# A change to a kernel

A Trainium2 kernel in raw Bass. Each change is traced through the code before it is run; then its result is given, and at the end why.

## The inputs

From the reference program:

~~~python
kernel_name = 'mk_prb_d1_jaxref_r8_756402'
_drawn_inputs = setup_inputs
def setup_inputs(seed: int=0):
    np.random.seed(seed)
    _w = jnp.asarray
    def _L0_attn_setup():
        import jax, jax.numpy as jnp
        import numpy as np
        HEADS = 16
        KV_HEADS = 8
        DIMS = 64
        IN_DIMS = 128
        B, S = (2, 256)
        def rope(x):
            seq_len, dim = (x.shape[-2], x.shape[-1])
            thetas = 1.0 / 1250 ** (jnp.arange(0, dim, 2) / dim)
            ang = jnp.arange(1, seq_len + 1)[:, None] * thetas[None, :]
            cos, sin = (jnp.cos(ang), jnp.sin(ang))
            xe, xo = (x[..., ::2], x[..., 1::2])
            real = xe * cos - xo * sin
            imag = xe * sin + xo * cos
            return jnp.stack([real, imag], axis=-1).reshape(x.shape)
        key = jax.random.key(seed)
        k1, k2, k3, k4, k5 = jax.random.split(key, 5)
        q = jax.random.normal(k1, (B, S, IN_DIMS), dtype=jnp.float32)
        sd = 1.0 / np.sqrt(IN_DIMS)
        Wq = jax.random.normal(k2, (IN_DIMS, HEADS * DIMS), dtype=jnp.float32) * sd
        Wk = jax.random.normal(k3, (IN_DIMS, KV_HEADS * DIMS), dtype=jnp.float32) * sd
        Wv = jax.random.normal(k4, (IN_DIMS, KV_HEADS * DIMS), dtype=jnp.float32) * sd
        Wo = jax.random.normal(k5, (HEADS * DIMS, IN_DIMS), dtype=jnp.float32) / np.sqrt(HEADS * DIMS)
        return {'q': q, 'Wq': Wq, 'Wk': Wk, 'Wv': Wv, 'Wo': Wo}
    _L0_attn_in = _L0_attn_setup()
    def _L0_ffn_setup():
        import jax, jax.numpy as jnp
        import numpy as np
        DIM = 128
        HIDDEN = 384
        SCALE = 1.0 / 127.0
        def _dequant(w_int, dtype):
            return w_int.astype(dtype) * jnp.asarray(SCALE, dtype)
        key = jax.random.key(seed)
        k_x, k_g, k_u, k_d = jax.random.split(key, 4)
        x = jax.random.normal(k_x, (4, 256, DIM), dtype=jnp.float32)
        w_gate = jax.random.randint(k_g, (HIDDEN, DIM), -127, 128, dtype=jnp.int32)
        w_up = jax.random.randint(k_u, (HIDDEN, DIM), -127, 128, dtype=jnp.int32)
        w_down = jax.random.randint(k_d, (DIM, HIDDEN), -127, 128, dtype=jnp.int32)
        return {'x': x, 'w_gate': w_gate, 'w_up': w_up, 'w_down': w_down}
    _L0_ffn_in = _L0_ffn_setup()
    _d = {'L0_attn_q': _L0_attn_in['q'], 'L0_attn_Wq': _L0_attn_in['Wq'], 'L0_attn_Wk': _L0_attn_in['Wk'], 'L0_attn_Wv': _L0_attn_in['Wv'], 'L0_attn_Wo': _L0_attn_in['Wo'], 'L0_ffn_w_gate': _L0_ffn_in['w_gate'], 'L0_ffn_w_up': _L0_ffn_in['w_up'], 'L0_ffn_w_down': _L0_ffn_in['w_down']}
    _x0 = _d['L0_attn_q']
    _d['L0_attn_q'] = jax.random.normal(jax.random.fold_in(jax.random.key(seed), 1), (4, 1024, 128), dtype=_x0.dtype)
    del _x0
    return _d
def setup_inputs(seed=0):
    import zlib
    import numpy as np
    out = dict(_drawn_inputs(seed))
    spreads = {}
    factors = {'L0_attn_Wq': 8.0, 'L0_attn_Wk': 8.0, 'L0_attn_Wv': 8.0, 'L0_attn_Wo': 8.0}
    for name, (base, spread) in spreads.items():
        noise = np.random.default_rng([zlib.crc32(name.encode()), seed]).standard_normal(out[name].shape)
        drawn = base * np.exp(spread * noise) if base else spread * noise
        out[name] = jnp.asarray(drawn.astype(out[name].dtype))
    for name, factor in factors.items():
        out[name] = (out[name] * factor).astype(out[name].dtype)
    return out
~~~

## The kernel

This version passes the check below. Parts that the changes do not touch are left out, as marked.

~~~python
import numpy as np
import concourse.bass as bass
from concourse import mybir
from contextlib import ExitStack
B, S, D = 4, 1024, 128
HEADS, DIMS = 16, 64
E = DIMS // 2
HG = 4
G = HEADS // HG
STEPS = B * G
UNITS = 2 * STEPS
HALF = S // 2
KT = S // 128
QT = HALF // 128
HID = 384
HT = HID // 128
NT = B * S // 128
SPLIT_K = 3 * E
SCORE_K = SPLIT_K + 2
RING = 4
EPS = 1e-5
# ... lines 22 to 27 stand in the diff
def build(nc, x, tables, w_qkv, wo_even, wo_odd, w_gu, w_down, ident_in, out):
    F32, F32R, I32 = mybir.dt.float32, mybir.dt.float32r, mybir.dt.int32
    ALU, ACT, AX = mybir.AluOpType, mybir.ActivationFunctionType, mybir.AxisListType
    NW = w_qkv.shape[2]
    NB = NW // 128
    xT_dram = nc.dram_tensor("xT_scratch", (128, 2, B * S), F32, kind="Internal").ap()
    w_dram = nc.dram_tensor("w_scratch", (128, G, 2, NW), F32, kind="Internal").ap()
    y_dram = nc.dram_tensor("y_scratch", (128, NT, D), F32, kind="Internal").ap()
    ctx = ExitStack()
    with ctx:
        def keep(name, shape, dt=F32, scope=ctx):
            return scope.enter_context(nc.sbuf_tensor(name, shape, dt))
        def sem(name):
            return ctx.enter_context(nc.semaphore(name))
        ident = keep("ident", [128, 128])
        ones = keep("ones", [128, E])
        w_stage = keep("w_stage", [128, 2, NB, 128], F32R)
        x_stage = keep("x_stage", [128, 2, S], F32R)
        table = keep("table", [128, 2, 4, HALF])
        rope = keep("rope", [128, 4, HALF])
        qk_stage = keep("qk_stage", [128, 4, 2, HALF], F32R)
        v_stage = keep("v_stage", [128, KT, 128])
        v_sb = [keep(f"v{n}", [128, KT, 128]) for n in range(2)]
        wo_sum = keep("wo_sum", [128, G, D])
        wo_stage = [keep(f"wo_stage{n}", [128, D]) for n in range(2)]
        row_max = keep("row_max", [128, TILES])
        max_hl = keep("max_hl", [128, 2, TILES])
        max_rows = keep("max_rows", [2 * TILES, 128])
        o_raw = keep("o_raw", [128, HALF])
        den = keep("den", [128, HALF])
        den_inv = keep("den_inv", [128, QT, HG])
        y_part = keep("y_part", [128, HALF])
        o_norm = keep("o_norm", [128, HALF])
        y_acc = keep("y_acc", [128, KT, D])
        wgu = keep("wgu", [128, 2, 2 * HT, 128], F32R)
# ... lines 63 to 107 stand in the diff
            sem("max_hi"), sem("max_lo"), sem("maxT_ready"), sem("maxT_read"))
        score_ready, prob_ready, pv_done, pair_done, sum_done, den_ready = (sem("score_ready"),
            sem("prob_ready"), sem("pv_done"), sem("pair_done"), sem("sum_done"), sem("den_ready"))
        o_read, den_read, denT_ready, inv_done, inv_spread, inv_ready = (sem("o_read"), sem("den_read"),
            sem("denT_ready"), sem("inv_done"), sem("inv_spread"), sem("inv_ready"))
        o_done, y_ready, y_read, y_added = sem("o_done"), sem("y_ready"), sem("y_read"), sem("y_added")
        block = ctx.enter_context(nc.Block())
        def at_least(eng, s, n):
            if isinstance(n, int) and n <= 0:
                return
            eng.wait_ge(s, n)
        def is_first(u):
            return isinstance(u, int) and u == 0
        def pairs_of_steps(eng, body):
            body(0, False)
            with eng.Fori(1, STEPS // 2 - 1) as i:
                body(i, False)
            body(STEPS // 2 - 1, True)
        def is_second(u):
            return isinstance(u, int) and u <= 1
        def capped(n, most):
# ... lines 129 to 151 stand in the diff
                sp.dma_start(x_stage[:].bitcast(F32), xT_dram[:, :, bass.ds(b * S, S)]).then_inc(wx_in, 16)
            def load_tables(g):
                sp.dma_start(table[:].rearrange("p t c q -> p (t c q)"),
                             tables[bass.ds(g, 1)].rearrange("g p t c q -> p (g t c q)")).then_inc(table_in, 16)
            def pack_half(n, t):
                for h in range(HG):
                    for r, parts in enumerate((slice(0, 3, 2), slice(0, 4, 3), slice(1, 3))):
                        sp.dma_start(qk_pack[n][r * E:(r + 1) * E, :, t, h, :].bitcast(F32),
                                     qk_stage[h * E:(h + 1) * E, parts, t, :].bitcast(F32)).then_inc(packed, 16)
                sp.dma_start(v_sb[n][:, t * QT:(t + 1) * QT, :], v_stage[:, t * QT:(t + 1) * QT, :]).then_inc(packed, 16)
            def pack_max(v, n, t):
# ... lines 163 to 190 stand in the diff
            def step(s, b, g, last_pair):
                n = g % 2
                if not (last_pair and n == 1):
                    at_least(sp, pv_done, 16 * s)
                if not last_pair:
                    nxt = g + 2
                    sp.wait_ge(proj_ready, 10 * s + 20)
                    sp.wait_ge(rope_done, 4 * s + 8)
                    load_wx(nxt % G, b + nxt // G)
                    load_tables(nxt % G)
                if not (last_pair and n == 1):
                    sp.wait_ge(lo_done, 4 * s + 6)
                    sp.wait_ge(v_staged, 2 * s + 3)
                    pack_half(1 - n, 0)
                sp.dma_start(wo_stage[n][:], wo_sum[:, g, :]).then_inc(wo_in, 16)
                if not (last_pair and n == 1):
                    sp.wait_ge(v_staged, 2 * s + 4)
                    sp.wait_ge(lo_done, 4 * s + 8)
                    pack_half(1 - n, 1)
                pack_max(2 * s + 1, n, 1)
                if g == 0 and not (isinstance(b, int) and b == 0):
# ... lines 212 to 214 left out
                    sp.dma_start(y_acc[:], y_dram[:, bass.ds(b * KT, KT), :]).then_inc(y_in, 16)
                if not (last_pair and n == 1):
                    pack_max(2 * s + 2, 1 - n, 0)
            def batch(b, last):
                for g in range(G):
                    step(4 * b + g, b, g, last and g >= G - 2)
            batch(0, False)
            with sp.Fori(1, B - 1) as b:
                batch(b, False)
            batch(B - 1, True)
            sp.wait_ge(y_added, UNITS)
            store_out(B - 1)
            sp.wait_ge(out_done, 16 * B)
# ... lines 228 to 256 stand in the diff
                if kt == 0:
                    at_least(pe, o_read, u)
                for h in range(HG):
                    last = mm(bank_o[h * E:(h + 1) * E, :], v_sb[n][:, kt, h * E:(h + 1) * E], prob[:, kt % RING, h, :],
                              start=kt == 0, stop=kt == KT - 1)
                last.then_inc(pv_done, 1)
            def denominators(u, t, z):
                if z == 0:
                    at_least(pe, y_read, u)
                    pe.wait_ge(v_staged, capped(u + 5, UNITS))
                else:
                    pe.wait_ge(sum_done, 5 * u + 5)
                part = prob_sum[:, t] if z == 1 else prob[:, (KT - 1) % RING]
                for h in range(HG):
                    last = mm(bank_m[h * E:(h + 1) * E, :], ones[:], part[:, h, :], start=z == 0, stop=z == 1)
                if z == 1:
                    last.then_inc(den_ready, 1)
            def transpose_den(u):
                pe.wait_ge(den_read, u + 1)
                for j in range(QT):
                    last = nc.tensor.transpose(bank_m[:, j * 128:(j + 1) * 128], den[:, j * 128:(j + 1) * 128], ident[:])
                last.then_inc(denT_ready, 1)
            def transpose_inv(u):
                pe.wait_ge(inv_spread, u + 1)
                for j in range(QT):
                    last = nc.tensor.transpose(bank_m[:, j * 128:(j + 1) * 128], den[:, j * 128:(j + 1) * 128], ident[:])
                last.then_inc(inv_ready, 1)
            def project_out(u, n, s):
                pe.wait_ge(o_done, u + 1)
                pe.wait_ge(wo_in, 16 * (s + 1))
                pe.wait_ge(v_staged, capped(u + 6, UNITS))
# ... lines 288 to 339 stand in the diff
                v, w = u + 1, u + 4
                v_n, v_t = (j, 1) if t == 0 else (1 - j, 0)
                do_max = not (last_pair and j == 1 and t == 1)
                tiles = iter(range(TILES))
                def maxima(count):
                    if do_max:
                        for _ in range(count):
                            max_tile(v, next(tiles), v_n, v_t)
                for kt in range(KT):
                    if kt == 0:
                        pe.wait_ge(max_packed, 16 * u + 16)
                        if do_max:
                            if t == 1:
                                pe.wait_ge(packed, 16 * PACKS * (s + 2))
                    for p in range(HG // 2):
                        for h in (2 * p, 2 * p + 1):
                            at_least(pe, prob_ready, 24 * u + 3 * kt + (-1, 0, 1, 1)[h])
                            mm(bank_s[:, h % 2, :],
                               qk_pack[j][0:SCORE_K, 1, kt // QT, h, (kt % QT) * 128:(kt % QT + 1) * 128],
                               qk_pack[j][0:SCORE_K, 0, t, h, :], start=True, stop=True).then_inc(score_ready, 1)
                        if p == 0:
                            if kt == 0 and do_max:
                                pe.wait_ge(rope_read, capped(4 * u + 14, 4 * UNITS))
                            if kt < 6:
                                maxima(AT_A[kt])
                            elif not last_pair:
                                if kt == 6:
                                    pe.wait_ge(max_read, TILES * (v + 1))
# ... lines 368 to 372 left out
                    if kt == 0 and do_max:
                        pe.wait_ge(rope_read, capped(4 * u + 16, 4 * UNITS))
# ... lines 375 to 411 left out
        def _(act):
            A = nc.scalar.activation
            def round_hi(c, w, t, s):
                act.wait_ge(rope_done, 2 * w + c + 1)
                at_least(act, packed, 16 * PACKS * s)
                nc.scalar.copy(qk_stage[:, 2 * c, t, :], rope[:, 2 * c, :]).then_inc(hi_done, 1)
            def stage_v(w, t, s):
                act.wait_ge(proj_ready, 5 * w + 5)
                at_least(act, packed, 16 * PACKS * s)
                nc.scalar.copy(v_stage[:, t * QT:(t + 1) * QT, :].rearrange("p n d -> p (n d)"), bank_m[:]).then_inc(v_staged, 1)
            def read_maxT(v):
# ... lines 423 to 449 stand in the diff
                nc.scalar.copy(o_raw[:], bank_o[:]).then_inc(o_read, 1)
            def read_den(u):
                act.wait_ge(den_ready, u + 1)
                at_least(act, inv_ready, u)
                nc.scalar.copy(den[:], bank_m[:]).then_inc(den_read, 1)
            def read_y(u):
                act.wait_ge(y_ready, u + 1)
                at_least(act, y_added, u)
                nc.scalar.copy(y_part[:], bank_m[:]).then_inc(y_read, 1)
            def slot(i, j, t, last_pair):
                u, s = 4 * i + 2 * j + t, 2 * i + j
                first = is_first(u)
                staged = not (last_pair and (j, t) != (0, 0))
                for kt in range(KT):
# ... lines 464 to 470 left out
                    for p in range(HG // 2):
                        if p == 0:
                            act.wait_ge(score_ready, 32 * u + 4 * kt + 2)
                            A(prob[:, kt % RING, 0:2, :], bank_s[:], ACT.Exp).then_inc(prob_ready, 1)
                        else:
                            for h in (2, 3):
                                act.wait_ge(score_ready, 32 * u + 4 * kt + h + 1)
                                A(prob[:, kt % RING, h, :], bank_s[:, h % 2, :], ACT.Exp).then_inc(prob_ready, 1)
                        at = (kt, p)
# ... lines 480 to 503 left out
        def _(dve):
            V = nc.vector
            def rotate(w, t, s):
                at_least(dve, lo_done, 2 * w)
                dve.wait_ge(table_in, 16 * (s + 1))
                for c in range(4):
                    dve.wait_ge(proj_ready, 5 * w + c + 1)
                    V.tensor_tensor(rope[:, c, :], scores[:, c, :], table[:, t, c, :], ALU.mult).then_inc(rope_read, 1)
# ... lines 512 to 520 stand in the diff
                at_least(dve, maxT_ready, v)
                V.tensor_copy(max_hl[:, 0, :].bitcast(F32R), row_max[:]).then_inc(max_hi, 1)
# ... lines 523 to 579 stand in the diff
                dve.wait_ge(pv_done, 8 * u + 5)
                V.tensor_tensor(prob[:, 4 % RING], prob[:, 4 % RING], prob[:, 5 % RING], ALU.add).then_inc(pair_done, 1)
            def invert(u):
                dve.wait_ge(denT_ready, u + 1)
                V.reciprocal(den_inv[:], bank_m[:].rearrange("p (j h e) -> p j h e", j=QT, h=HG)[:, :, :, 0]).then_inc(inv_done, 1)
                dve.wait_ge(inv_done, u + 1)
                V.tensor_copy(den[:].rearrange("p (j h e) -> p j h e", j=QT, h=HG),
                              den_inv[:].unsqueeze(3).to_broadcast([128, QT, HG, E])).then_inc(inv_spread, 1)
            def normalise(u):
                dve.wait_ge(inv_ready, u + 1)
                dve.wait_ge(o_read, u + 1)
                at_least(dve, y_ready, u)
                V.tensor_tensor(o_norm[:], o_raw[:], bank_m[:], ALU.mult).then_inc(o_done, 1)
            def slot(i, j, t, last_pair):
# ... lines 594 to 603 left out
                if not is_first(u):
                    normalise(u - 1)
                pair_sum(u)
                if not last_pair:
                    rotate(u + 4, t, 2 * i + j + 2)
# ... lines 609 to 612 left out
            pairs_of_steps(dve, body)
            invert(UNITS - 1)
            normalise(UNITS - 1)
        @block.gpsimd
        def _(pool):
            TT = nc.gpsimd.tensor_tensor
            def split_lo(w, t):
# ... lines 620 to 632 stand in the diff
                at_least(pool, den_ready, u - 1)
                pool.wait_ge(prob_ready, 24 * u + 6)
                TT(prob_sum[:, t], prob[:, 0], prob[:, 1], ALU.add).then_inc(sum_done, 1)
                for n, kt in enumerate((2, 3, 4, 6)):
                    if kt == 4:
                        pool.wait_ge(pair_done, u + 1)
                    else:
                        pool.wait_ge(prob_ready, 24 * u + 3 * kt + 3)
                    pool.wait_ge(sum_done, 5 * u + n + 1)
                    TT(prob_sum[:, t], prob_sum[:, t], prob[:, kt % RING], ALU.add).then_inc(sum_done, 1)
            def add_out(u, t, b):
                pool.wait_ge(y_read, u + 1)
                pool.wait_ge(y_in, 16 * b + 16)
                at_least(pool, y_added, u)
                y = y_acc[:, t * QT:(t + 1) * QT, :].rearrange("p n d -> p (n d)")
                TT(y, y_part[:], y, ALU.add).then_inc(y_added, 1)
# ... lines 649 to 680 left out
def kernel(**inputs):
# ... lines 682 to 687 left out
    cols = [wq[:, 2 * p], wq[:, 2 * p + 1], wk[:, p], wk[:, swapped], wv]
    w_qkv = np.stack([c.reshape(D, G, 128) for c in cols], axis=2).transpose(1, 0, 2, 3).reshape(G, D, 5 * 128)
# ... lines 690 to 707 left out
~~~

## The check

Each version is built for the chip and then run in the instruction-level simulator with its race detector on. The run must end, and the outputs must be finite and agree with the reference within bounds. A version can fail by a data race, a semaphore race, a deadlock, NaN or inf, wrong values, a read of memory that it has not written, or a refusal by the build. The simulator fills memory that was never written with NaN and refuses most reads of bytes that still belong to an earlier tile.

## Change 1, to the kernel above

~~~diff
--- before.py
+++ after.py
@@ -22,6 +22,11 @@
 TILES = HG * QT
 PACKS = 2 * 13
 UNITS_B = UNITS // B
+CHUNKS = B * S // HALF
+FF = CHUNKS * HT
+GROUPS = [slice(0, KT), slice(KT, NT)]
+FIRST_TILE = 7
+PROJECT_AT = {9: 2, 15: 3}
 SCALE = float(np.float32(1.0 / 127.0))
 AT_A = [1, 1, 1, 1, 1, 1]
 AT_B = [2, 2, 2, 2, 2, 0]
@@ -63,45 +68,44 @@
         wdn = keep("wdn", [128, HT, D])
         qk_pack = [None, None]
         with ExitStack() as early:
+            xn = keep("xn", [128, NT, D], F32, early)
+            w_raw = keep("w_raw", [128, G, NB, 128], F32, early)
             wgu_int = keep("wgu_int", [128, 2 * HT, 128], I32, early)
             wdn_int = keep("wdn_int", [128, HT, D], I32, early)
-            wo_e = keep("wo_e", [128, G, D], F32, early)
-            wo_o = keep("wo_o", [128, G, D], F32, early)
-            w_split = keep("w_split", [128, G, 2, NW], F32R, early)
-            wgu_f = keep("wgu_f", [128, 2 * HT, 128], F32, early)
-        qk_pack[0] = keep("qk_pack0", [128, 2, 2, HG, HALF], F32R)
-        with ExitStack() as early:
-            xn = keep("xn", [128, NT, D], F32, early)
-            w_raw = keep("w_raw", [128, G, NW], F32, early)
             stats = keep("stats", [128, NT, 6], F32, early)
             mean_var = keep("mean_var", [128, NT, 2], F32, early)
             rstd = keep("rstd", [128, 4, NT], F32, early)
+        qk_pack[0] = keep("qk_pack0", [128, 2, 2, HG, HALF], F32R)
         with ExitStack() as early:
-            x_ffn = keep("x_ffn", [128, 2, S], F32R, early)
+            w_split = keep("w_split", [128, G, 2, NB, 128], F32R, early)
             hidden = keep("hidden", [128, HT, HALF], F32, early)
-            silu = keep("silu", [128, HALF], F32, early)
-            y_ffn = keep("y_ffn", [128, KT, D], F32, early)
+            silu = keep("silu", [128, 2, HALF], F32, early)
         qk_pack[1] = keep("qk_pack1", [128, 2, 2, HG, HALF], F32R)
         with ExitStack() as early:
-            xT_hl = keep("xT_hl", [128, 2, B * S], F32, early)
+            xT_hl = keep("xT_hl", [128, 2, B * S], F32R, early)
         prob = keep("prob", [128, RING, HG, HALF])
         with ExitStack() as early:
             x_all = keep("x_all", [128, NT, D], F32, early)
         prob_sum = keep("prob_sum", [128, 2, HG, HALF])
+        wgu_f = y_acc[:, 0:2 * HT, :]
+        wo_e = o_norm[:].rearrange("p (g d) -> p g d", g=G)
+        wo_o = den[:].rearrange("p (g d) -> p g d", g=G)
+        y_ffn = [o_raw, y_part, o_norm, den]
         bank_o = ctx.enter_context(nc.psum_tensor("bank_o", [128, 512], F32))
         bank_m = ctx.enter_context(nc.psum_tensor("bank_m", [128, 512], F32))
         bank_s = ctx.enter_context(nc.psum_tensor("bank_s", [128, 2, 512], F32))
         scores = ctx.enter_context(nc.psum_tensor("scores", [128, 4, 512], F32))
-        where = [bank_o, bank_s[:, 0, :], bank_s[:, 1, :], bank_m] + [scores[:, c, :] for c in range(4)]
-        x_in, const_in, w_saved, xT_saved = sem("x_in"), sem("const_in"), sem("w_saved"), sem("xT_saved")
-        wx_in, table_in, xf_in, y_saved, y_in = sem("wx_in"), sem("table_in"), sem("xf_in"), sem("y_saved"), sem("y_in")
+        where = [bank_o, bank_s[:, 0, :], bank_s[:, 1, :]]
+        x0_in, x_in, w_in, ffn_in, wo_loaded = sem("x0_in"), sem("x_in"), sem("w_in"), sem("ffn_in"), sem("wo_loaded")
+        w_saved, xT_saved, wx_in, table_in = sem("w_saved"), sem("xT_saved"), sem("wx_in"), sem("table_in")
+        y_saved, y_in = sem("y_saved"), sem("y_in")
         packed, max_packed, wo_in, out_done = sem("packed"), sem("max_packed"), sem("wo_in"), sem("out_done")
         stats_done, aggr_done, var_done, sqrt_done = sem("stats_done"), sem("aggr_done"), sem("var_done"), sem("sqrt_done")
         newton, xn_done, xT_ready, xT_hi, xT_lo = sem("newton"), sem("xn_done"), sem("xT_ready"), sem("xT_hi"), sem("xT_lo")
         w_hi, w_lo, filled, gu_f, gu_hi, gu_lo, wo_done = (sem("w_hi"), sem("w_lo"), sem("filled"), sem("gu_f"),
                                                           sem("gu_hi"), sem("gu_lo"), sem("wo_done"))
         gate_ready, up_ready, silu_done, hid_done = sem("gate_ready"), sem("up_ready"), sem("silu_done"), sem("hid_done")
-        down_ready, yf_done = sem("down_ready"), sem("yf_done")
+        down_ready, down_read, yf_done, rstd_done = sem("down_ready"), sem("down_read"), sem("yf_done"), sem("rstd_done")
         proj_ready, rope_read, rope_done, hi_done, lo_done, v_staged = (sem("proj_ready"), sem("rope_read"),
             sem("rope_done"), sem("hi_done"), sem("lo_done"), sem("v_staged"))
         max_ready, max_read, max_hi, max_lo, maxT_ready, maxT_read = (sem("max_ready"), sem("max_read"),
@@ -129,23 +133,16 @@
             return min(n, most) if isinstance(n, int) else n
         @block.sync
         def _(sp):
-            for b in range(B):
+            sp.dma_start(x_all[:, 0:KT, :], x[0].rearrange("(n p) d -> p n d", p=128)).then_inc(x0_in, 16)
+            sp.dma_start(ident[:], ident_in).then_inc(w_in, 16)
+            sp.dma_start(w_raw[:].rearrange("p g c m -> p g (c m)"), w_qkv.rearrange("g p n -> p g n")).then_inc(w_in, 16)
+            for b in range(1, B):
                 sp.dma_start(x_all[:, b * KT:(b + 1) * KT, :], x[b].rearrange("(n p) d -> p n d", p=128)).then_inc(x_in, 16)
-            sp.dma_start(ident[:], ident_in).then_inc(const_in, 16)
-            sp.dma_start(w_raw[:], w_qkv.rearrange("g p n -> p g n")).then_inc(const_in, 16)
-            sp.dma_start(wgu_int[:], w_gu).then_inc(const_in, 16)
-            sp.dma_start(wdn_int[:], w_down).then_inc(const_in, 16)
-            sp.dma_start(wo_e[:], wo_even).then_inc(const_in, 16)
-            sp.dma_start(wo_o[:], wo_odd).then_inc(const_in, 16)
             sp.dma_start(table[:], tables[0]).then_inc(table_in, 16)
-            sp.wait_ge(w_hi, G)
-            sp.wait_ge(w_lo, G)
-            sp.dma_start(w_dram, w_split[:].bitcast(F32)).then_inc(w_saved, 16)
-            sp.wait_ge(xT_hi, B * S // 512)
-            sp.wait_ge(xT_lo, B * S // 512)
-            sp.dma_start(xT_dram, xT_hl[:]).then_inc(xT_saved, 16)
-            sp.wait_ge(w_saved, 16)
-            sp.wait_ge(xT_saved, 16)
+            sp.dma_start(wgu_int[:], w_gu).then_inc(ffn_in, 16)
+            sp.dma_start(wdn_int[:], w_down).then_inc(ffn_in, 16)
+            sp.dma_start(wo_e, wo_even).then_inc(wo_loaded, 16)
+            sp.dma_start(wo_o, wo_odd).then_inc(wo_loaded, 16)
             def load_wx(g, b):
                 sp.dma_start(w_stage[:].bitcast(F32).rearrange("p a c m -> p a (c m)"),
                              w_dram[:, bass.ds(g, 1), :, :].rearrange("p g a n -> p (g a) n")).then_inc(wx_in, 16)
@@ -163,28 +160,26 @@
                 sp.wait_ge(maxT_read, v + 1)
                 sp.dma_start(qk_pack[n][SPLIT_K:SCORE_K, 0, t].bitcast(F32).rearrange("r h q -> r (h q)"),
                              max_rows[:]).then_inc(max_packed, 16)
-            load_wx(0, 0)
+            sp.wait_ge(rope_read, 8)
+            load_tables(1)
             sp.wait_ge(lo_done, 4)
             sp.wait_ge(v_staged, 2)
-            load_wx(1, 0)
-            load_tables(1)
-            sp.wait_ge(gu_lo, 1)
-            sp.wait_ge(wo_done, 1)
+            sp.wait_ge(xT_ready, NT // 4)
+            sp.wait_ge(w_hi, G)
+            sp.wait_ge(w_lo, G)
+            sp.wait_ge(gu_f, 2)
             pack_half(0, 0)
             pack_half(0, 1)
-            for b in range(B):
-                at_least(sp, down_ready, 2 * b)
-                if b == 0:
-                    sp.wait_ge(xT_lo, B * S // 512)
-                    sp.wait_ge(xT_ready, B * S // 512)
-                sp.dma_start(x_ffn[:].bitcast(F32), xT_dram[:, :, b * S:(b + 1) * S]).then_inc(xf_in, 16)
-                if b > 0:
-                    sp.wait_ge(yf_done, 2 * b)
-                    sp.dma_start(y_dram[:, (b - 1) * KT:b * KT, :], y_ffn[:]).then_inc(y_saved, 16)
-            sp.wait_ge(yf_done, 2 * B)
-            sp.dma_start(y_dram[:, (B - 1) * KT:B * KT, :], y_ffn[:]).then_inc(y_saved, 16)
-            sp.wait_ge(y_saved, 16 * B)
-            sp.dma_start(y_acc[:], y_dram[:, 0:KT, :]).then_inc(y_in, 16)
+            sp.dma_start(w_dram, w_split[:].rearrange("p g a c m -> p g a (c m)").bitcast(F32)).then_inc(w_saved, 16)
+            sp.wait_ge(xT_hi, NT // 4)
+            sp.wait_ge(xT_lo, NT // 4)
+            sp.dma_start(xT_dram, xT_hl[:].bitcast(F32)).then_inc(xT_saved, 16)
+            for c in range(2, CHUNKS):
+                sp.wait_ge(yf_done, c - 1)
+                sp.dma_start(y_dram[:, c * QT:(c + 1) * QT, :].rearrange("p n d -> p (n d)"), y_ffn[c % 4][:]).then_inc(y_saved, 16)
+            sp.wait_ge(w_saved, 16)
+            sp.wait_ge(xT_saved, 16)
+            sp.wait_ge(y_saved, 16 * (CHUNKS - 2))
             pack_max(0, 0, 0)
             def store_out(b):
                 sp.dma_start(out[bass.ds(b, 1)].rearrange("b (n p) d -> p (b n) d", p=128), y_acc[:]).then_inc(out_done, 16)
@@ -228,29 +223,32 @@
         @block.tensor
         def _(pe):
             mm = nc.tensor.matmul
-            def project(c, w, t, s):
+            def project(c, w, t, s, w_from=w_stage, x_from=x_stage):
                 cols = slice(t * HALF, (t + 1) * HALF)
-                pe.wait_ge(wx_in, 32 * (s + 1))
+                if w_from is w_stage:
+                    pe.wait_ge(wx_in, 32 * (s - 1))
                 at_least(pe, rope_read, 4 * w + c - 3)
                 for n, (a, r) in enumerate(((0, 0), (1, 0), (0, 1))):
-                    last = mm(scores[:, c, :], w_stage[:, a, c, :], x_stage[:, r, cols], start=n == 0, stop=n == 2)
+                    last = mm(scores[:, c, :], w_from[:, a, c, :], x_from[:, r, cols], start=n == 0, stop=n == 2)
                 last.then_inc(proj_ready, 1)
-            def project_v(w, t):
+            def project_v(w, t, w_from=w_stage, x_from=x_stage):
                 for j in range(QT):
                     at = t * HALF + j * 128
                     for n, (a, r) in enumerate(((0, 0), (1, 0), (0, 1))):
-                        last = mm(bank_m[:, j * 128:(j + 1) * 128], x_stage[:, r, at:at + 128], w_stage[:, a, 4, :],
+                        last = mm(bank_m[:, j * 128:(j + 1) * 128], x_from[:, r, at:at + 128], w_from[:, a, 4, :],
                                   start=n == 0, stop=n == 2)
                 last.then_inc(proj_ready, 1)
-            def max_tile(v, m, n, t):
-                at_least(pe, max_read, TILES * v + m - 1)
+            def max_tile(v, m, n, t, places=2):
+                at_least(pe, max_read, TILES * v + m + 1 - places)
                 h = m // QT
                 for c in range(2):
-                    last = mm(scores[:, 2 * (m % 2) + c, :], qk_pack[n][0:SPLIT_K, 0, t, h, (m % QT) * 128:(m % QT + 1) * 128],
+                    last = mm(scores[:, 2 * (m % places) + c, :], qk_pack[n][0:SPLIT_K, 0, t, h, (m % QT) * 128:(m % QT + 1) * 128],
                               qk_pack[n][0:SPLIT_K, 1, c, h, :], start=True, stop=True)
                 last.then_inc(max_ready, 1)
             def transpose_max(v):
                 pe.wait_ge(max_lo, v + 1)
+                if is_first(v):
+                    pe.wait_ge(hid_done, FF)
                 nc.tensor.transpose(bank_m[0:2 * TILES, 0:128], max_hl[:].rearrange("p a m -> p (a m)"), ident[:]).then_inc(maxT_ready, 1)
             def pv(u, kt, n):
                 pe.wait_ge(prob_ready, 24 * u + 3 * kt + 3)
@@ -288,52 +286,79 @@
                 for j in range(QT):
                     last = mm(bank_m[:, j * D:(j + 1) * D], o_norm[:, j * 128:(j + 1) * 128], wo_stage[n][:], start=True, stop=True)
                 last.then_inc(y_ready, 1)
-            pe.wait_ge(const_in, 16 * 6)
-            for n in range(NT // 4):
+            def transpose_x(n):
                 pe.wait_ge(xn_done, 4 * n + 4)
+                at_least(pe, xT_hi, n - 2)
+                at_least(pe, xT_lo, n - 2)
                 for k in range(4):
-                    last = nc.tensor.transpose(where[n][:, k * 128:(k + 1) * 128], xn[:, 4 * n + k, :], ident[:])
+                    last = nc.tensor.transpose(where[n % 3][:, k * 128:(k + 1) * 128], xn[:, 4 * n + k, :], ident[:])
                 last.then_inc(xT_ready, 1)
+            def project_early(w):
+                for c in range(4):
+                    project(c, w, w % 2, w // 2, w_split[:, w // 2], xT_hl)
+            def project_v_early(w):
+                at_least(pe, v_staged, w)
+                project_v(w, w % 2, w_split[:, w // 2], xT_hl)
+            pe.wait_ge(w_in, 32)
+            for n in range(2):
+                transpose_x(n)
+            pe.wait_ge(xT_hi, 2)
+            pe.wait_ge(xT_lo, 2)
+            for w in range(2):
+                pe.wait_ge(w_hi, 1)
+                pe.wait_ge(w_lo, 1)
+                project_early(w)
+                project_v_early(w)
+            for n in range(2, NT // 4):
+                transpose_x(n)
             pe.wait_ge(xT_hi, NT // 4)
             pe.wait_ge(xT_lo, NT // 4)
-            for w in range(4):
-                for c in range(4):
-                    project(c, w, w % 2, w // 2)
-                at_least(pe, v_staged, w)
-                project_v(w, w % 2)
-            pe.wait_ge(rope_read, 16)
-            pe.wait_ge(v_staged, 4)
+            pe.wait_ge(w_hi, G)
+            pe.wait_ge(w_lo, G)
+            pe.wait_ge(v_staged, 2)
+            pe.wait_ge(rope_read, 8)
             pe.wait_ge(gu_lo, 1)
             pe.wait_ge(gu_hi, 1)
             pe.wait_ge(gu_f, 2)
-            pe.wait_ge(packed, 16 * PACKS)
             gate_bank = [bank_o, bank_s[:, 0, :]]
-            for c in range(2 * B):
-                if c % 2 == 0:
-                    pe.wait_ge(xf_in, 16 * (c // 2 + 1))
-                    for m in range(4):
-                        max_tile(0, 2 * c + m, 0, 0)
-                cols = slice((c % 2) * HALF, (c % 2 + 1) * HALF)
-                for m in range(HT):
-                    n = c * HT + m
-                    for k, (dst, q) in enumerate(((gate_bank[n % 2], m), (bank_m, HT + m))):
-                        if k == 0:
-                            at_least(pe, silu_done, n - 1)
-                        else:
-                            at_least(pe, hid_done, n)
-                        for z, (a, r) in enumerate(((0, 0), (1, 0), (0, 1))):
-                            last = mm(dst[:, :], wgu[:, a, q, :], x_ffn[:, r, cols], start=z == 0, stop=z == 2)
-                        last.then_inc(gate_ready if k == 0 else up_ready, 1)
-                pe.wait_ge(hid_done, HT * (c + 1))
-                at_least(pe, yf_done, c)
+            up_bank = [bank_m, bank_s[:, 1, :]]
+            down_bank = scores[:, 3, :]
+            def down(n):
+                pe.wait_ge(hid_done, n + 1)
+                if n % HT == 0:
+                    at_least(pe, down_read, n // HT)
                 for j in range(QT):
-                    for m in range(HT):
-                        last = mm(bank_s[:, 1, j * D:(j + 1) * D], hidden[:, m, j * 128:(j + 1) * 128], wdn[:, m, :],
-                                  start=m == 0, stop=m == HT - 1)
+                    last = mm(down_bank[:, j * D:(j + 1) * D], hidden[:, n % HT, j * 128:(j + 1) * 128], wdn[:, n % HT, :],
+                              start=n % HT == 0 and j == 0, stop=n % HT == HT - 1 and j == QT - 1)
                 last.then_inc(down_ready, 1)
+            for n in range(FF):
+                cols = slice(n // HT * HALF, (n // HT + 1) * HALF)
+                for k, (dst, q) in enumerate(((gate_bank[n % 2], n % HT), (up_bank[n % 2], HT + n % HT))):
+                    if k == 0:
+                        at_least(pe, silu_done, n - 1)
+                    else:
+                        at_least(pe, hid_done, n - 1)
+                    for z, (a, r) in enumerate(((0, 0), (1, 0), (0, 1))):
+                        last = mm(dst[:, :], wgu[:, a, q, :], xT_hl[:, r, cols], start=z == 0, stop=z == 2)
+                    last.then_inc(gate_ready if k == 0 else up_ready, 1)
+                if FIRST_TILE <= n < FIRST_TILE + TILES:
+                    if n == FIRST_TILE:
+                        pe.wait_ge(packed, 16 * PACKS)
+                    max_tile(0, n - FIRST_TILE, 0, 0, 1)
+                if n > 0:
+                    down(n - 1)
+                if n in PROJECT_AT:
+                    w = PROJECT_AT[n]
+                    pe.wait_ge(max_read, n - FIRST_TILE + 1)
+                    pe.wait_ge(down_read, n // HT)
+                    project_early(w)
+                    pe.wait_ge(hid_done, n + 1)
+                    project_v_early(w)
+                    pe.wait_ge(v_staged, w + 1)
+                    pe.wait_ge(rope_read, 4 * w + 4)
             transpose_max(0)
-            pe.wait_ge(yf_done, 2 * B)
-            pe.wait_ge(silu_done, 2 * B * HT)
+            down(FF - 1)
+            pe.wait_ge(down_read, CHUNKS)
             pe.wait_ge(filled, 3)
             def slot(i, j, t, last_pair):
                 u, s = 4 * i + 2 * j + t, 2 * i + j
@@ -423,27 +448,55 @@
                 act.wait_ge(maxT_ready, v + 1)
                 at_least(act, max_packed, 16 * v)
                 nc.scalar.copy(max_rows[:], bank_m[0:2 * TILES, 0:128]).then_inc(maxT_read, 1)
-            act.wait_ge(var_done, 1)
-            A(rstd[:, 1, :], rstd[:, 0, :], ACT.Sqrt).then_inc(sqrt_done, 1)
-            act.wait_ge(const_in, 16 * 6)
-            for g in range(G):
-                nc.scalar.copy(w_split[:, g, 0, :], w_raw[:, g, :]).then_inc(w_hi, 1)
+            def root(k):
+                tiles = GROUPS[k]
+                act.wait_ge(var_done, k + 1)
+                A(rstd[:, 1, tiles], rstd[:, 0, tiles], ACT.Sqrt).then_inc(sqrt_done, 1)
+            def round_w(g):
+                nc.scalar.copy(w_split[:, g, 0], w_raw[:, g]).then_inc(w_hi, 1)
+            def round_x(n):
+                act.wait_ge(xT_ready, n + 1)
+                nc.scalar.copy(xT_hl[:, 0, n * 512:(n + 1) * 512], where[n % 3][:, :]).then_inc(xT_hi, 1)
+            root(0)
+            act.wait_ge(w_in, 32)
+            round_w(0)
+            for n in range(2):
+                round_x(n)
+            root(1)
+            for g in range(1, G):
+                round_w(g)
             act.wait_ge(gu_f, 1)
-            nc.scalar.copy(wgu[:, 0], wgu_f[:]).then_inc(gu_hi, 1)
-            for n in range(NT // 4):
-                act.wait_ge(xT_ready, n + 1)
-                nc.scalar.copy(xT_hl[:, 0, n * 512:(n + 1) * 512].bitcast(F32R), where[n][:, :]).then_inc(xT_hi, 1)
-            for w in range(4):
+            nc.scalar.copy(wgu[:, 0], wgu_f).then_inc(gu_hi, 1)
+            for w in range(2):
                 stage_v(w, w % 2, w // 2)
-                if w < 3:
+                for c in range(2):
+                    round_hi(c, w, w % 2, w // 2)
+            for n in range(2, NT // 4):
+                round_x(n)
+            gate_bank = [bank_o, bank_s[:, 0, :]]
+            def read_down(c):
+                act.wait_ge(down_ready, HT * (c + 1))
+                if c < 2:
+                    act.wait_ge(gu_lo, 1)
+                    to = y_acc[:, c * QT:(c + 1) * QT, :].rearrange("p n d -> p (n d)")
+                else:
+                    act.wait_ge(wo_done, 1)
+                    at_least(act, y_saved, 16 * (c - 5))
+                    to = y_ffn[c % 4][:]
+                nc.scalar.copy(to, scores[:, 3, :]).then_inc(down_read, 1)
+            for n in range(FF):
+                act.wait_ge(gate_ready, n + 1)
+                at_least(act, hid_done, n - 1)
+                A(silu[:, n % 2, :], gate_bank[n % 2][:, :], ACT.Silu).then_inc(silu_done, 1)
+                if n > 0 and n % HT == 0:
+                    read_down(n // HT - 1)
+                if n in PROJECT_AT:
+                    stage_v(PROJECT_AT[n], PROJECT_AT[n] % 2, PROJECT_AT[n] // 2)
+                if PROJECT_AT.get(n - 2) == 2:
                     for c in range(2):
-                        round_hi(c, w, w % 2, w // 2)
-            gate_bank = [bank_o, bank_s[:, 0, :]]
-            for n in range(2 * B * HT):
-                act.wait_ge(gate_ready, n + 1)
-                at_least(act, hid_done, n)
-                A(silu[:], gate_bank[n % 2][:, :], ACT.Silu).then_inc(silu_done, 1)
+                        round_hi(c, 2, 0, 1)
             read_maxT(0)
+            read_down(CHUNKS - 1)
             def read_o(u):
                 act.wait_ge(pv_done, 8 * u + 8)
                 at_least(act, o_done, u)
@@ -512,9 +565,10 @@
                 for k in range(2):
                     dve.wait_ge(rope_read, 4 * w + 2 * k + 2)
                     V.tensor_tensor(rope[:, 2 * k, :], rope[:, 2 * k, :], rope[:, 2 * k + 1, :], ALU.add).then_inc(rope_done, 1)
-            def reduce_tile(v, m):
+            def reduce_tile(v, m, places=2):
                 dve.wait_ge(max_ready, TILES * v + m + 1)
-                V.tensor_reduce(row_max[:, m:m + 1], scores[:, 2 * (m % 2):2 * (m % 2) + 2, :].rearrange("p c k -> p (c k)"),
+                at = 2 * (m % places)
+                V.tensor_reduce(row_max[:, m:m + 1], scores[:, at:at + 2, :].rearrange("p c k -> p (c k)"),
                                 axis=AX.X, op=ALU.max).then_inc(max_read, 1)
             def split_max(v):
                 dve.wait_ge(max_read, TILES * v + TILES)
@@ -523,57 +577,66 @@
                 dve.wait_ge(max_hi, v + 1)
                 V.tensor_tensor(max_hl[:, 1, :], row_max[:], max_hl[:, 0, :], ALU.subtract).then_inc(max_lo, 1)
             V.memset(ones[:], 1.0).then_inc(filled, 1)
-            dve.wait_ge(x_in, 16 * B)
-            for n in range(NT):
-                V.bn_stats(stats[:, n, :], x_all[:, n, :]).then_inc(stats_done, 1)
-            for n in range(NT):
-                dve.wait_ge(stats_done, n + 1)
-                V.bn_aggr(mean_var[:, n, :], stats[:, n, :]).then_inc(aggr_done, 1)
-            dve.wait_ge(aggr_done, NT)
-            V.tensor_scalar(rstd[:, 0, :], mean_var[:, :, 1], EPS, None, ALU.add).then_inc(var_done, 1)
-            dve.wait_ge(sqrt_done, 1)
-            V.reciprocal(rstd[:, 2, :], rstd[:, 1, :]).then_inc(newton, 1)
-            dve.wait_ge(newton, 1)
-            V.tensor_tensor(rstd[:, 3, :], rstd[:, 2, :], rstd[:, 2, :], ALU.mult).then_inc(newton, 1)
-            dve.wait_ge(newton, 2)
-            V.tensor_tensor(rstd[:, 1, :], rstd[:, 3, :], rstd[:, 0, :], ALU.mult).then_inc(newton, 1)
-            dve.wait_ge(newton, 3)
-            V.tensor_scalar(rstd[:, 3, :], rstd[:, 1, :], -0.5, 1.5, ALU.mult, ALU.add).then_inc(newton, 1)
-            dve.wait_ge(newton, 4)
-            V.tensor_tensor(rstd[:, 1, :], rstd[:, 2, :], rstd[:, 3, :], ALU.mult).then_inc(newton, 1)
-            dve.wait_ge(newton, 5)
-            for n in range(NT):
+            def layernorm_stats(k):
+                tiles = GROUPS[k]
+                for n in range(tiles.start, tiles.stop):
+                    V.bn_stats(stats[:, n, :], x_all[:, n, :]).then_inc(stats_done, 1)
+                for n in range(tiles.start, tiles.stop):
+                    dve.wait_ge(stats_done, n + 1)
+                    V.bn_aggr(mean_var[:, n, :], stats[:, n, :]).then_inc(aggr_done, 1)
+                dve.wait_ge(aggr_done, tiles.stop)
+                V.tensor_scalar(rstd[:, 0, tiles], mean_var[:, tiles, 1], EPS, None, ALU.add).then_inc(var_done, 1)
+                dve.wait_ge(sqrt_done, k + 1)
+                V.reciprocal(rstd[:, 2, tiles], rstd[:, 1, tiles]).then_inc(newton, 1)
+                dve.wait_ge(newton, 4 * k + 1)
+                V.tensor_tensor(rstd[:, 3, tiles], rstd[:, 2, tiles], rstd[:, 2, tiles], ALU.mult).then_inc(newton, 1)
+                dve.wait_ge(newton, 4 * k + 2)
+                V.tensor_tensor(rstd[:, 1, tiles], rstd[:, 3, tiles], rstd[:, 0, tiles], ALU.mult).then_inc(newton, 1)
+                dve.wait_ge(newton, 4 * k + 3)
+                V.tensor_scalar(rstd[:, 3, tiles], rstd[:, 1, tiles], -0.5, 1.5, ALU.mult, ALU.add).then_inc(newton, 1)
+                dve.wait_ge(newton, 4 * k + 4)
+                V.tensor_tensor(rstd[:, 1, tiles], rstd[:, 2, tiles], rstd[:, 3, tiles], ALU.mult).then_inc(rstd_done, 1)
+            def low_w(g):
+                dve.wait_ge(w_hi, g + 1)
+                V.tensor_tensor(w_split[:, g, 1], w_raw[:, g], w_split[:, g, 0].bitcast(F32), ALU.subtract).then_inc(w_lo, 1)
+            def low_x(n):
+                dve.wait_ge(xT_hi, n + 1)
+                V.tensor_tensor(xT_hl[:, 1, n * 512:(n + 1) * 512], where[n % 3][:, :],
+                                xT_hl[:, 0, n * 512:(n + 1) * 512].bitcast(F32), ALU.subtract).then_inc(xT_lo, 1)
+            dve.wait_ge(x0_in, 16)
+            layernorm_stats(0)
+            dve.wait_ge(rstd_done, 1)
+            for n in range(KT):
                 V.tensor_scalar(xn[:, n, :], x_all[:, n, :], mean_var[:, n, 0:1], rstd[:, 1, n:n + 1],
                                 ALU.subtract, ALU.mult).then_inc(xn_done, 1)
-            dve.wait_ge(const_in, 16 * 6)
-            for g in range(G):
-                dve.wait_ge(w_hi, g + 1)
-                V.tensor_tensor(w_split[:, g, 1, :], w_raw[:, g, :], w_split[:, g, 0, :].bitcast(F32), ALU.subtract).then_inc(w_lo, 1)
-            V.tensor_scalar(wgu_f[:], wgu_int[:], SCALE, None, ALU.mult).then_inc(gu_f, 1)
+            low_w(0)
+            for n in range(2):
+                low_x(n)
+            dve.wait_ge(x_in, 16 * (B - 1))
+            layernorm_stats(1)
+            for g in range(1, G):
+                low_w(g)
+            dve.wait_ge(ffn_in, 32)
+            V.tensor_scalar(wgu_f, wgu_int[:], SCALE, None, ALU.mult).then_inc(gu_f, 1)
             V.tensor_scalar(wdn[:], wdn_int[:], SCALE, None, ALU.mult).then_inc(gu_f, 1)
-            V.tensor_tensor(wo_sum[:], wo_e[:], wo_o[:], ALU.add).then_inc(wo_done, 1)
+            rotate(0, 0, 0)
             dve.wait_ge(gu_hi, 1)
-            V.tensor_tensor(wgu[:, 1], wgu_f[:], wgu[:, 0].bitcast(F32), ALU.subtract).then_inc(gu_lo, 1)
-            for n in range(NT // 4):
-                dve.wait_ge(xT_hi, n + 1)
-                V.tensor_tensor(xT_hl[:, 1, n * 512:(n + 1) * 512], where[n][:, :], xT_hl[:, 0, n * 512:(n + 1) * 512],
-                                ALU.subtract).then_inc(xT_lo, 1)
-            for w in range(4):
-                rotate(w, w % 2, w // 2)
-            for c in range(2 * B):
-                if c % 2 == 0:
-                    for m in range(4):
-                        reduce_tile(0, 2 * c + m)
-                at_least(dve, down_ready, c)
-                for m in range(HT):
-                    n = c * HT + m
-                    dve.wait_ge(silu_done, n + 1)
-                    dve.wait_ge(up_ready, n + 1)
-                    V.tensor_tensor(hidden[:, m, :], silu[:], bank_m[:], ALU.mult).then_inc(hid_done, 1)
-                dve.wait_ge(down_ready, c + 1)
-                at_least(dve, y_saved, 16 * (c // 2))
-                V.tensor_tensor(y_ffn[:, (c % 2) * QT:(c % 2 + 1) * QT, :].rearrange("p n d -> p (n d)"), bank_s[:, 1, :],
-                                x_all[:, c * QT:(c + 1) * QT, :].rearrange("p n d -> p (n d)"), ALU.add).then_inc(yf_done, 1)
+            V.tensor_tensor(wgu[:, 1], wgu_f, wgu[:, 0].bitcast(F32), ALU.subtract).then_inc(gu_lo, 1)
+            dve.wait_ge(wo_loaded, 32)
+            V.tensor_tensor(wo_sum[:], wo_e, wo_o, ALU.add).then_inc(wo_done, 1)
+            rotate(1, 1, 0)
+            for n in range(2, NT // 4):
+                low_x(n)
+            up_bank = [bank_m, bank_s[:, 1, :]]
+            for n in range(FF):
+                dve.wait_ge(silu_done, n + 1)
+                dve.wait_ge(up_ready, n + 1)
+                at_least(dve, down_ready, n + 1 - HT)
+                V.tensor_tensor(hidden[:, n % HT, :], silu[:, n % 2, :], up_bank[n % 2][:, :], ALU.mult).then_inc(hid_done, 1)
+                if FIRST_TILE <= n < FIRST_TILE + TILES:
+                    reduce_tile(0, n - FIRST_TILE, 1)
+                if n in PROJECT_AT:
+                    rotate(PROJECT_AT[n], PROJECT_AT[n] % 2, PROJECT_AT[n] // 2)
             split_max(0)
             def pair_sum(u):
                 dve.wait_ge(prob_ready, 24 * u + 18)
@@ -620,13 +683,35 @@
                 for k in range(2):
                     pool.wait_ge(hi_done, 2 * w + k + 1)
                     TT(qk_stage[:, 2 * k + 1, t, :], rope[:, 2 * k, :], qk_stage[:, 2 * k, t, :].bitcast(F32), ALU.subtract).then_inc(lo_done, 1)
-            for w in range(3):
+            pool.wait_ge(rstd_done, 2)
+            for n in range(KT, NT):
+                nc.gpsimd.tensor_scalar(xn[:, n, :], x_all[:, n, :], mean_var[:, n, 0:1], rstd[:, 1, n:n + 1],
+                                        ALU.subtract, ALU.mult).then_inc(xn_done, 1)
+            for w in range(2):
                 split_lo(w, w % 2)
+            pool.wait_ge(xT_ready, NT // 4)
+            pool.wait_ge(xn_done, NT)
+            pool.wait_ge(w_hi, G)
+            pool.wait_ge(w_lo, G)
+            pool.wait_ge(gu_f, 2)
+            pool.wait_ge(lo_done, 4)
+            nc.gpsimd.memset(qk_pack[0][SPLIT_K:SCORE_K, 1].bitcast(F32), -1.0).then_inc(filled, 1)
+            def add_x(c):
+                pool.wait_ge(down_read, c + 1)
+                to = y_acc[:, c * QT:(c + 1) * QT, :].rearrange("p n d -> p (n d)") if c < 2 else y_ffn[c % 4][:]
+                done = TT(to, to, x_all[:, c * QT:(c + 1) * QT, :].rearrange("p n d -> p (n d)"), ALU.add)
+                if c < 2:
+                    done.then_inc(y_in, 8)
+                else:
+                    done.then_inc(yf_done, 1)
+            for c in range(CHUNKS):
+                if c == 4:
+                    split_lo(2, 0)
+                add_x(c)
             pool.wait_ge(w_saved, 16)
-            pool.wait_ge(gu_lo, 1)
-            pool.wait_ge(lo_done, 6)
-            nc.gpsimd.memset(qk_pack[0][SPLIT_K:SCORE_K, 1].bitcast(F32), -1.0).then_inc(filled, 1)
-            pool.wait_ge(y_saved, 16 * B)
+            pool.wait_ge(proj_ready, 20)
+            pool.wait_ge(down_ready, FF)
+            pool.wait_ge(yf_done, CHUNKS - 2)
             nc.gpsimd.memset(qk_pack[1][SPLIT_K:SCORE_K, 1].bitcast(F32), -1.0).then_inc(filled, 1)
             pool.wait_ge(filled, 3)
             def add_probs(u, t):
~~~

### Trace

1. Hunks in order.
- Constants: `CHUNKS`=8, `FF`=24, `GROUPS` 0:8 and 8:32, `FIRST_TILE`=7, `PROJECT_AT`.
- Allocation: early scopes regrouped; `wgu_f`, `wo_e`, `wo_o`, `y_ffn` alias `y_acc`, `o_norm`, `den`, `o_raw`, `y_part`; `where` has 3 banks; new semaphores.
- SP loads: `x0_in`, `w_in`, `x_in`, `ffn_in`, `wo_loaded`.
- SP prologue: packs, saves, six `y_dram` stores on `y_saved`.
- PE helpers: `wx_in` count, `places`, `hid_done` wait.
- PE prologue: transposes, early projections, FFN, `down` in `scores[:, 3]`.
- ACT: `root`, `round_x`, `read_down`, silu in two slots.
- DVE: `reduce_tile` places; layernorm in two groups; hidden.
- Pool: `xn` tiles 8 to 31, `add_x`, `y_in` by 8, memsets.

2. Space per partition. First scope: 16384+10240+3072+1536+768+256+512 = 32768, equal to `qk_pack0` (2·2·4·512·4). Second scope: 20480+6144+4096 = 30720, under `qk_pack1`. `xT_hl` 32768 matches `prob`, `x_all` 16384 matches `prob_sum`. No scope outgrows its successor.

3. Overlays: is an early tensor overwritten while it is still read?
- `pack_half(0, ·)` follows `xT_ready` 8 (implies `xn_done` 32, so `xn`, `mean_var`, `rstd` are finished), `w_hi`/`w_lo` 4 and `gu_f` 2. The pool memset carries the same waits.
- `pack_half(1, ·)` covers `w_split`, `hidden`, `silu`. SP has passed `w_saved`, `proj_ready` 20 and `yf_done` 6, which implies `down_read` 8 and `down_ready` 24.
- `prob` over `xT_hl`: `xT_saved` precedes `pack_max(0,0,0)`, and PE waits `max_packed` before the first score.
- `prob_sum` over `x_all`: pool waits `yf_done` 6 and `filled` 3 first, on the same partitions per core.

4. `xn_done` now has two producers. Pool starts after `rstd_done` 2. DVE reaches that after `low_x(1)` waits `xT_hi` 2, which needs `xT_ready` 2 and so `xn_done` 8. The waits at 4 and 8 are met by DVE alone; 12 to 32 by Pool.

5. Transposes. n=3 reuses `where[0]` and waits `xT_hi`, `xT_lo` 1; n=7 reuses `where[1]` of n=4 and waits 5. ACT and DVE reads of one bank are separated by `dve.wait_ge(xT_hi, n + 1)`. The first gate matmul follows `xT_lo` 8.

6. Prologue cycle? ACT `root(1)` needs `var_done` 2, which DVE gives after `low_x(1)`; `round_x(1)` is earlier on ACT. `project(c, 1)` needs `rope_read` 1 to 4 from `rotate(0)`, which follows `low_w(3)` and `ffn_in`. `rotate(1)` needs `lo_done` 2 from `split_lo(0)`, fed by `round_hi(·, 0)`. `round_x(2)` comes after `round_hi(·, 1)`, and `low_x(2)` after `rotate(1)`. Every chain ends at an earlier instruction.

7. Counts of loads. The two `load_wx` prologue calls and their 64 increments are gone. Step 0 loads g=2, and `project` at s=2 waits 32·1 = 32. `load_tables(1)` follows `rope_read` 8, so the table is read out and `table_in` goes 16 then 32.

8. FFN loop. Gate n waits `silu_done` n−1 (reader of n−2), up n waits `hid_done` n−1, silu slot n waits `hid_done` n−1, hidden n waits `down_ready` n−2 (`down(n−3)`, issued at trip n−2). `bank_m` at n=0 follows `v_staged` 2. In `down`, only j=0 of the chunk's first matmul has `start`. The Trainium skill, "PSUM — Partial Sum Buffer", gives this idiom: one clearing matmul for the bank, later column groups overwrite where the bit is clear. The columns here are disjoint, so trips two and three accumulate correctly.

9. Projections inside the loop. n=9: `down(8)` ended chunk 2; PE waits `max_read` 3 and `down_read` 3 before writing `scores[0..3]`, `hid_done` 10 before `bank_m`, then `v_staged` 3 and `rope_read` 12 before going on. ACT gives `read_down(2)` and `stage_v(2)` at its n=9. n=15: `max_read` 9, `down_read` 5; `rotate(3)` needs `lo_done` 6 from `split_lo(2, 0)`, which follows `add_x(3)` (`down_read` 4, ACT n=12) and `round_hi` at n=11. Max tiles run n=7 to 22, sixteen in all, each waiting `max_read` m. `transpose_max(0)` waits `hid_done` 24, and the slots wait `down_read` 8. Banks and counts agree.

10. Aliases, first writes. `read_down(0)` into `y_acc` waits `gu_lo` 1, which follows `gu_hi`. `read_down(2)` and `(3)` into `o_norm` and `den` wait `wo_done`. c=4 and 5 are first uses of `o_raw` and `y_part`. Batch 0 stays in `y_acc`; tiles 8 to 31 go to `y_dram`, which are the ones reloaded for b≥1.

11. Alias reuse and `y_saved`. SP runs `sp.wait_ge(yf_done, c - 1)` then a store with `.then_inc(y_saved, 16)`, for c=2 to 7, with no wait on `y_saved` between stores. ACT runs `at_least(act, y_saved, 16 * (c - 5))`: nothing for c≤5, 16 for c=6 (rewrites `o_norm`, source of store 2), 32 for c=7 (rewrites `den`, source of store 3). Is store 3 issued only after store 2 has completed? Store 3 needs `yf_done` 2, from `add_x(3)`, from `down_read` 4; `read_down(3)` has no `y_saved` wait. The same holds for stores 4 and 5. So stores 2 to 5 are unordered on one semaphore, and the value 16 can be filled by any of them or by a mix. The Trainium skill, "DMA: Bandwidth & Descriptors", states that completion is not FIFO per issuing engine and that with two DMAs in flight on one semaphore a partial count can pass before the first has landed. In the old code the DVE wait on `y_saved` preceded the `yf_done` that released the next store; that link went with the removed block. The waits at 16 and 32 are ambiguous on every schedule, and the overwrite of `o_norm` is thereby not tied to store 2. The final wait at 96 counts all six and is sound.

12. `y_in`. Pool adds 8 twice, and `add_out` waits 16 at b=0; later loads from SP add 16 each, giving 16·b+16. The Trainium skill, "Trainium Kernel Development and Optimization", says compute semaphores increment by 1 and DMA ones by 16; this line departs from that and mixes both producers. Whether the builder refuses it is not settled by the printed lines. The SP waits before the reload are left out.

13. Operands. Pool touches only SBUF: `read_down` moves PSUM out on ACT. Each DVE instruction has at most one PSUM input. `xT_hl` and `w_split` are written as F32R by ACT and DVE and read so by PE.

14. Weighing. Space, banks, counts and cycles close in steps 2 to 10. The fault of step 11 rests on printed lines and is structural: the wait for `y_saved` 16 can be met by different stores, and it comes before the write to `o_norm` that it fails to guard. A refusal over the increment of 8 would come earlier but is only possible. The forecast is a semaphore race on `y_saved`, with a data race report on `o_norm` as the next most likely form.

Verdict before the run: it fails with a semaphore race (chance of passing: 17 in 100).

### Result

The version failed with a data race.

~~~text
RaceCondition: Serialization hazard (Pool instruction with Q7 core 0 writing SBUF partitions 96-111 then Pool instruction with Q7 core 6 writing SBUF partitions 96-111): the earlier instruction is Pool instruction #34 and engine Pool is only synchronized with Pool instructions through #33 when the current instruction issues; two Q7 cores both reading, or both writing, the same 16 SBUF partitions at the same time can corrupt data and hang the Pool engine (seen on trn2 hardware). Make the Pool engine wait for the earlier instruction's completion before it issues the current one.
Earlier instruction:
I-7016 :  PL Memset wait:S[lo_done]>=4 out=[dt.float32@qk_pack0_set+790528:[[8192, 2], [1, 4096]]] mode=Const constant=3212836864  update:S[filled]++1
Current instruction:
I-7018 :  PL TensorTensor out=[dt.float32@y_acc_set:[[1024, 128], [1, 512]]] in=[dt.float32@y_acc_set:[[1024, 128], [1, 512]], dt.float32@x_all_set:[[4096, 128], [1, 512]]] op=AluOpType.add  update:S[y_in]+=8
~~~

## Trying a fix

The memset of `qk_pack[0]` starts at partition 96, so its Q7 core 0 writes 96-111; `add_x(0)` covers 128 partitions, where core 6 writes them. `pool.wait_ge(lo_done, 4)` precedes the memset and covers only instructions through #33. `add_x(0)` waits only for `down_read`, which says nothing of memset #34. The change put `add_x` behind that memset without a completion wait. The repair must supply one there: `filled` 2 needs both the `ones` memset and this one, since the third increment follows later on Pool. The `qk_pack[1]` memset already has `yf_done` before it and `filled` 3 after it. Step 11's separate `y_saved` fault is also mended: each store waits for its predecessor, so later increments follow those that ACT counts at 16 and 32.

~~~diff
--- before.py
+++ after.py
@@ -177,4 +177,5 @@
             for c in range(2, CHUNKS):
                 sp.wait_ge(yf_done, c - 1)
+                at_least(sp, y_saved, 16 * (c - 2))
                 sp.dma_start(y_dram[:, c * QT:(c + 1) * QT, :].rearrange("p n d -> p (n d)"), y_ffn[c % 4][:]).then_inc(y_saved, 16)
             sp.wait_ge(w_saved, 16)
@@ -697,4 +698,5 @@
             pool.wait_ge(lo_done, 4)
             nc.gpsimd.memset(qk_pack[0][SPLIT_K:SCORE_K, 1].bitcast(F32), -1.0).then_inc(filled, 1)
+            pool.wait_ge(filled, 2)
             def add_x(c):
                 pool.wait_ge(down_read, c + 1)
~~~

Pool now sees the memset complete before any 128-partition addition. The DVE increment comes from its first instruction, so `filled` 2 cannot deadlock. Store c waits for 16·(c−2), which only earlier stores supply; store 2 waits for nothing and the total stays 96, so ACT's waits can be met. No space or bank changes. The remaining risk is the mixed use of `y_in`, whose Pool increments of 8 precede its DMA increments, or a conflict with left-out lines. Chance of passing: 77 in 100.

The patched version passed the check.

The run confirms that the patched version passes the simulator's check; it was not run on a chip. `pool.wait_ge(filled, 2)` cures the Pool fault with a real completion wait. The `at_least(sp, y_saved, 16 * (c - 2))` hunk was not tested alone, so no run shows that it was needed. It gives up the overlap of the six `y_dram` stores, stores from different buffers included; one semaphore for each `y_ffn` buffer would keep that overlap.

## Why change 1 failed

The deciding rule is the message's: two Q7 cores must not write the same 16 partitions at once, even in different tensors. The Trainium skill, "GPSIMD Engine Reference", states that consecutive Pool instructions are no barrier between cores. Before the change only the second memset, with the same start partition, followed the first, and then `pool.wait_ge(filled, 3)`. The message says that such a pair can corrupt data and hang the Pool engine, as seen on trn2 hardware; this kernel was not run on the chip.

The trace in hindsight. No step examined the memset's neighbour on Pool. Step 3 checked only what precedes it: "The pool memset carries the same waits." For `prob_sum` the same step named the waits `yf_done` 6 and `filled` 3, but its words "on the same partitions per core" were never tested against the two-partition memset, whose cores are counted from its start partition. Of Pool, step 13 checked only that "Pool touches only SBUF".

Step 11's fault on `y_saved` stands in the code: stores 2 to 5 share one semaphore unordered. The increment that takes it past 16 is ordered neither after ACT's wait nor after the increments which that wait counts. The patched version orders the stores; no run shows the fault failing alone. Step 14 ranked it first wrongly: the Pool pair can issue from `down_read` 1, long before `read_down(6)`. Step 12's refusal did not occur, and the patched version passes with the increments of 8 on `y_in` unchanged.

To carry over. When a change puts two Pool compute instructions next to each other, count the Q7 cores of each operand from its own start partition. If different cores read, or write, the same 16 partitions, or one reads what the other wrote, check that Pool waits for the earlier instruction's completion before it issues the later one. Two different tensors do not remove the hazard, and either instruction may be the narrow one.
